# A change to a kernel

A Trainium2 kernel in raw Bass. Each change is traced through the code before it is run; then its result is given, and at the end why.

## The inputs

The reference program's inputs, by name, type and shape:

~~~text
x: float32 [32, 32, 512]
ctx_1024: float32 [32, 257, 512]
mask_1x1xSxS2_ik0: int32 [1, 1, 32, 257]
L0_xattn_Wq: float32 [512, 512]
L0_xattn_bq: float32 [512]
L0_xattn_Wk: float32 [512, 512]
L0_xattn_bk: float32 [512]
L0_xattn_Wv: float32 [512, 512]
L0_xattn_bv: float32 [512]
L0_xattn_Wo: float32 [512, 512]
L0_xattn_bo: float32 [512]
L0_attn_Wq: float32 [512, 512]
L0_attn_bq: float32 [512]
L0_attn_Wk: float32 [512, 512]
L0_attn_bk: float32 [512]
L0_attn_Wv: float32 [512, 512]
L0_attn_bv: float32 [512]
L0_ffn_W1: float32 [8, 512, 2048]
L0_ffn_W2: float32 [8, 2048, 512]
L0_ffn_Wg: float32 [512, 8]
L0_ffn_bg: float32 [8]
~~~

## The kernel

This version passes the check below. Parts that the changes do not touch are left out, as marked.

~~~python
from contextlib import ExitStack
from itertools import count
import concourse.bass as bass
from concourse import mybir
F32 = mybir.dt.float32
F16 = mybir.dt.float16
I32 = mybir.dt.int32
U32 = mybir.dt.uint32
ALU = mybir.AluOpType
ACT = mybir.ActivationFunctionType
AX_X = mybir.AxisListType.X
P = 128
B, S, D = 32, 32, 512
L = 257
H = 16
DK = D // H
KC = D // P
HC = P // DK
T = B * S
NT = T // P
PB = 2
STEPS = B // PB
# ... lines 23 to 28 stand in the diff
CB = CAP - P
ROUNDS = -(-T // CAP)
PIECES = 8
NF = D // 2
HT = NT // 2
EPS = 1e-5
SX = 2.0 ** 8
SW = 2.0 ** 12
# ... lines 37 to 44 left out
def perceiver_block(nc, i, out):
    ctx = ExitStack()
    with ctx:
        def sem(name):
            return ctx.enter_context(nc.semaphore(name))
        KB = 1024
# ... lines 51 to 57 stand in the diff
            n = 2 if dt == F16 else 4
            for x in shape:
                n *= x
            return n
        def view(off, shape, dt, parts=P):
# ... lines 63 to 75 left out
            def take(self, shape, dt, parts=P):
                v = view(self.at, shape, dt, parts)
                self.at += -(-size(shape, dt) // 32) * 32
                assert self.at <= self.end, (self.at, self.end)
                return v
# ... lines 81 to 83 left out
        ident16 = keep.take([P], F16)
# ... lines 85 to 95 left out
        recip = keep.take([PAIRS], F32)
# ... lines 97 to 122 left out
        ab = [keep.take([2, 2, 4], F16) for _ in range(2)]
        xa = Region(28 * KB, 204 * KB)
        q_off = xa.at
        qT = [xa.take([KC, T], F16) for _ in range(2)]
        wk_off = xa.at
        wk = [xa.take([KC, D], F16) for _ in range(2)]
        wv = [xa.take([KC, D], F16) for _ in range(2)]
        wo_off = xa.at
        wo = [xa.take([KC, D], F16) for _ in range(2)]
        attT = [xa.take([KC, T], F16) for _ in range(2)]
        lnT = attT
        stage_off = xa.at
        ctx_stage = [xa.take([KC, PB * LM], F32) for _ in range(2)]
        ctx_hl = [[xa.take([KC, PB * LM], F16) for _ in range(2)] for _ in range(2)]
        wq = ctx_hl[1]
        kT_off = xa.at
        kT = [xa.take([KC, PB, L + 1], F16) for _ in range(2)]
        v_hl = [xa.take([PB * 2, D], F16) for _ in range(2)]
        q_bd = [xa.take([KC, PB, P], F16) for _ in range(2)]
# ... lines 142 to 153 stand in the diff
        klast = [xa.take([KC, B], F16) for _ in range(2)]
        ctxl_stage = xa.take([KC, B], F32)
        ctxl = [xa.take([KC, B], F16) for _ in range(2)]
        bk_col = xa.take([KC], F32)
        bv_col = xa.take([KC], F32)
        mask_int = view(sm_off, [L], I32)
# ... lines 160 to 166 left out
        assert wt_off >= xa.at
# ... lines 168 to 182 left out
        dft = [fa.take([2, 2, NF], F16) for _ in range(2)]
        idft = fa.take([KC, NF], F32)
# ... lines 185 to 188 left out
        spec = [[fa.take([KC, D], F32) for _ in range(2)] for _ in range(3)]
# ... lines 190 to 204 left out
        hid_hl = [ea.take([FC, CAP], F16) for _ in range(2)]
        hid_f = [ea.take([2, CAP], F32) for _ in range(4)]
        xs = ea.take([KC, 2, CAP], F16)
        yT = ea.take([KC, CAP], F32)
        y_rows = [ea.take([D], F32), ea.take([D], F32, parts=CB)]
# ... lines 210 to 219 stand in the diff
        e_landed0 e_landed1 e_landed2 e_landed3 e_hi e_lo perm_done xs_ps xs_done h_ps gelu_done h_hi h_lo
        y_ps y_done yt_ps y_out ids_done rows_landed scattered shifted ranks_moved""".split()
        s = {n: sem(n) for n in names}
        def from_zero(count):
            return max(count, 0) if isinstance(count, int) else count
# ... lines 225 to 232 left out
        def _(sp):
# ... lines 234 to 238 left out
            for src, dst in ((i["ident16"], ident16), (i["bq"], bq_col), (i["bk"], bk_col),
# ... lines 240 to 251 left out
            sp.dma_start(ctx_stage[0], i["ctx_t"][0]).then_inc(s["ctx_landed0"], 16)
            sp.wait_ge(s["w_lo"], 2)
            sp.dma_start(ctx_stage[1], i["ctx_t"][1]).then_inc(s["ctx_landed1"], 16)
# ... lines 255 to 262 left out
            sp.wait_ge(s["last_lo"], 2)
            for n in range(2):
                sp.dma_start(i["vlast_dram"][n], vlast[n]).then_inc(s["vlast_stored"], 16)
            sp.wait_ge(s["vlast_stored"], 32)
            for rows, n in ((0, 0), (PAIRS, 0), (2 * PAIRS, 1), (3 * PAIRS, 1)):
# ... lines 268 to 279 stand in the diff
            sp.dma_start(idft, i["idft"]).then_inc(s["idft_landed"], 16)
            def load_piece(e, n, done):
                sp.wait_ge(s["e_lo"], done)
                src = i["w1"] if n < 4 else i["w2"]
                sp.dma_start(e_stage[n % 4], src[bass.ds(e * 4 + n % 4, 1)].rearrange("a p x -> p (a x)")
                             ).then_inc(s[f"e_landed{n % 4}"], 16)
            sp.wait_ge(s["fold_ps"], 3 * KC)
            sp.wait_ge(s["pv_free"], STEPS * PB)
            for n in range(PIECES):
                load_piece(0, n, from_zero(n - 3))
            sp.wait_ge(s["x2_done"], NT)
            sp.dma_start(i["x2_dram"].rearrange("(t p) d -> p t d", p=P), x_tok).then_inc(s["x2_stored"], 16)
            def rest_of_round(r):
                with sp.Fori(1, E) as e:
# ... lines 294 to 297 left out
            with sp.If(sp.value_load(more_rounds[0:1, 0:1], min_val=0, max_val=1) > 0):
                with sp.Fori(1, ROUNDS) as r:
# ... lines 300 to 303 left out
        def _(pool):
            g = nc.gpsimd
            def power(n):
                ts = slice(LN_GROUPS[n][0], LN_GROUPS[n][-1] + 1)
# ... lines 308 to 313 left out
            g.memset(vl_cur, 0.0).then_inc(s["last_zero"], 1)
            for n in range(KC * 2):
                pool.wait_ge(s["q_f32"], n + 1)
                half, c = divmod(n, KC)
                g.tensor_copy(qT[0][:, c, half * D:(half + 1) * D], q_f[n % 2]).then_inc(s["q_hi"], 1)
# ... lines 319 to 332 stand in the diff
                    pool.wait_ge(s["pv_ps"], from_zero(st * 2 - 2))
                    pool.sem_inc(s["pool_waits"], 1)
                    g.tensor_tensor(vl_cur[0:LAST_ROWS],
# ... lines 336 to 347 stand in the diff
                    for n in range(2):
                        for b in range(PB):
                            g.tensor_tensor(q_bd[n][:, :, b, :].rearrange("p c (r q) -> p c r q", r=HC),
                                            qT[n][:, :, bass.ds(st * (PB * S) + b * S, S)].unsqueeze(2)
                                            .broadcast_to((P, KC, HC, S)),
                                            own_head.unsqueeze(1).unsqueeze(3).broadcast_to((P, KC, HC, S)), ALU.mult)
                        last = g.tensor_copy(kT[n][:, :, :, LM], klast[n][:, :, bass.ds(st * PB, PB)])
                    last.then_inc(s["q_ready"], 1)
                if prev:
                    pool.wait_ge(s["pv_free"], st * 2)
                    pool.sem_inc(s["pool_waits"], 1)
                    for n in range(2):
# ... lines 360 to 370 stand in the diff
            with pool.Fori(1, STEPS // 2 - 1) as k:
                for par in range(2):
                    step(k * 2 + par)
            step(STEPS - 2)
            weight_sums(2)
            step(STEPS - 1)
            step(STEPS, cur=False)
            def l2_lo(t):
                pool.wait_ge(s["l2_hi"], t + 1)
                g.tensor_tensor(l2_tile(1, t), l2_f[:, t, :], l2_tile(0, t), ALU.subtract).then_inc(s["l2_lo"], 1)
# ... lines 381 to 390 left out
            def scatter(n):
                pool.wait_ge(s["y_out"], n + 1)
                pool.sem_inc(s["pool_waits"], 1)
# ... lines 394 to 398 left out
            def expert(n, prev=True):
                for k in range(FC // 2):
                    pool.wait_ge(s["gelu_done"], n * 8 + k + 1)
                    pool.sem_inc(s["pool_waits"], 1)
# ... lines 403 to 407 left out
                pool.sem_inc(s["pool_waits"], 1)
# ... lines 409 to 412 left out
            def round_(r):
# ... lines 414 to 418 left out
                pool.sem_inc(s["pool_waits"], 1)
# ... lines 420 to 425 left out
        def _(act):
            a = nc.scalar
            def hi(dst, src, scale):
                return a.activation(dst, src, ACT.Copy, scale=scale)
            def weight_hi(dst, src, landed):
                act.wait_ge(s[landed], 16)
                hi(dst[0], src, SW).then_inc(s["w_hi"], 1)
# ... lines 433 to 440 left out
            for n in range(KC * 2):
# ... lines 442 to 446 left out
                act.wait_ge(s["q_lo"], from_zero(n - 1))
                c = n % KC
                a.activation(q_f[n % 2], (BC, BD)[n % 2][:], ACT.Identity, bias=bq_scaled[:, c:c + 1],
                             scale=1.0 / SW).then_inc(s["q_f32"], 1)
                if n == 4:
                    act.wait_ge(s["ctxl_landed"], 16)
                    hi(ctxl[0], ctxl_stage, SX).then_inc(s["ctxl_split"], 1)
                    act.wait_ge(s["ab_split"], 1)
                    hi(ab[0], ab_sd, SW).then_inc(s["ab_split"], 1)
                    weight_hi(wv, wv_stage, "wv_landed")
                if n == 5:
                    weight_hi(wo, wo_stage, "wo_landed")
                if n == 6:
                    act.wait_ge(s["ctx_landed0"], 16)
                    hi(ctx_hl[0][0], ctx_stage[0], SX).then_inc(s["split_hi"], 1)
            act.wait_ge(s["last_ps"], 1)
            hi(klast[0], BE[:, 0:KC * B].rearrange("p (c b) -> p c b", c=KC), SK / (SX * SW)).then_inc(s["last_hi"], 1)
            act.wait_ge(s["last_ps"], 2)
            hi(vlast[0], BF[0:B, :], 1.0 / SW).then_inc(s["last_hi"], 1)
            def mixing_weights_hi(k, n):
# ... lines 467 to 469 left out
                hi(wt[k][n][0], (wt_sum[k], wt_b[k])[n], SW).then_inc(s["wt_hi"], 1)
            def fold_hi(n):
                act.wait_ge(s["fold_ps"], n + 1)
                hi(wf[n // KC][0][:, n % KC, :], FOLD_BANKS[n % 4][:], SF / (SW * SW)).then_inc(s["fold_hi"], 1)
            def step(st, par, landed, cur=True, prev=True, nxt=True, mixing=None):
                n0 = st * 8
# ... lines 476 to 482 stand in the diff
                        fold_hi(2 * c + 1)
# ... lines 484 to 490 stand in the diff
                    act.wait_ge(s["s_neg"], m * 2 + 1 + b)
                    for j in range(b * KC, b * KC + KC):
                        a.activation(sm[:, j, :], sm[:, j, :], ACT.Exp, bias=neg_max[:, j:j + 1],
                                     scale=ISD / (SX * SK), accum_out=score_sums[:, j:j + 1]
                                     ).then_inc(s["exp_done"], 1)
# ... lines 496 to 520 stand in the diff
                if prev:
                    act.wait_ge(s["att_copied"], from_zero(st - 1))
                    for b in range(PB):
                        act.wait_ge(s["pv_ps"], st * 2 - 1 + b)
                        for r in range(HC):
                            rows = slice(r * DK, (r + 1) * DK)
                            last = hi(att_st[0][rows, :, b, :],
                                      (BG, BH)[b][rows, :].rearrange("p (c x) -> p c x", c=KC)[:, :, r * S:(r + 1) * S],
                                      1.0 / SP_)
                        last.then_inc(s["pv_hi"], 1)
# ... lines 531 to 534 left out
                if cur:
                    exp(st, 0)
                v_hi(2)
                if cur:
                    p_hi(st, 0)
                v_hi(3)
            step(0, 0, 16, prev=False)
# ... lines 542 to 549 left out
            hi(dft_bias, BG[:, 0:KC * 4].rearrange("p (c m) -> p c m", c=KC), 1.0 / (SW * SW)).then_inc(s["abias_done"], 1)
            def piece_hi(n, k):
                act.wait_ge(s[f"e_landed{k % 4}"], n * 32 + (16 * (k // 4) + 16))
                hi(w_hl[k][0], e_stage[k % 4], SG if k < 4 else S2).then_inc(s["e_hi"], 1)
            tokens_hi(ln1T_tile, NT, 0)
            act.wait_ge(s["abias_done"], 1)
            def l2_split(t):
# ... lines 557 to 560 left out
                hi(l2_tile(0, t), l2_f[:, t, :], 1.0).then_inc(s["l2_hi"], 1)
# ... lines 562 to 565 left out
            for n, (m, c, half) in enumerate(SPEC_ORDER):
# ... lines 567 to 573 left out
                if n == 18:
                    act.wait_ge(s["gate_landed"], 16 * 8)
                    hi(wg_hl[0], wg_stage, SG).then_inc(s["wg_split"], 1)
# ... lines 577 to 596 left out
            def expert(n, nxt=True):
                for k in range(FC // 2):
                    act.wait_ge(s["h_ps"], n * 8 + k + 1)
                    act.wait_ge(s["h_lo"], from_zero(n * 8 + k - 3))
# ... lines 601 to 608 left out
                for c in range(KC):
                    act.wait_ge(s["y_ps"], n * 4 + c + 1)
                    hi(yT[:, c, :], (BC, BD)[c % 2][:, 0:CAP], 1.0 / (S2 * SH)).then_inc(s["y_done"], 1)
# ... lines 612 to 626 left out
        def _(dve):
            v = nc.vector
            chain = count(1)
            def lo(dst, src, scale, h):
                return v.scalar_tensor_tensor(dst, src, scale, h, ALU.mult, ALU.subtract)
            def variances(ts, scale=1.0):
# ... lines 633 to 636 left out
                v.tensor_scalar(var_eps[:, ts[0]:ts[-1] + 1], mean_var[:, ts[0]:ts[-1] + 1, 1], EPS, scale, ALU.add,
                                ALU.mult).then_inc(s["ln_var"], 1)
            def normalise(n, dst):
                dve.wait_ge(s["ln_rstd"], n + 1)
                for t in LN_GROUPS[n]:
                    v.tensor_scalar(dst[:, t, :], x_tok[:, t, :], mean_var[:, t, 0:1], rstd[:, t:t + 1],
                                    ALU.subtract, ALU.mult).then_inc(s["ln_out"], 1)
# ... lines 644 to 648 left out
            def weight_lo(n, w, src):
                dve.wait_ge(s["w_hi"], n + 1)
                lo(w[1], src, SW, w[0]).then_inc(s["w_lo"], 1)
# ... lines 652 to 662 left out
            v.tensor_scalar(bq_scaled, bq_col, SX, None, ALU.mult).then_inc(s["bq_done"], 1)
# ... lines 664 to 668 left out
            v.tensor_scalar(k_bias[0], bk_all, SK, None, ALU.mult).then_inc(s["chain_dve"], 1)
# ... lines 670 to 672 left out
            def query_lo(n):
                half, c = divmod(n, KC)
                cols = slice(half * D, (half + 1) * D)
                dve.wait_ge(s["q_hi"], n + 1)
                v.tensor_tensor(qT[1][:, c, cols], q_f[n % 2], qT[0][:, c, cols], ALU.subtract).then_inc(s["q_lo"], 1)
# ... lines 678 to 683 left out
            v.tensor_scalar(bv_bc[0], bv_all, SW, None, ALU.mult).then_inc(s["chain_dve"], 1)
# ... lines 685 to 688 left out
            v.tensor_tensor(ab_sd[:, 1], ab_stage[:, 0], ab_stage[:, 1], ALU.subtract).then_inc(s["ab_split"], 1)
# ... lines 690 to 692 left out
            lo(ctxl[1], ctxl_stage, SX, ctxl[0]).then_inc(s["ctxl_split"], 1)
            dve.wait_ge(s["ab_split"], 2)
            lo(ab[1], ab_sd, SW, ab[0]).then_inc(s["ab_split"], 1)
# ... lines 696 to 700 left out
            lo(ctx_hl[0][1], ctx_stage[0], SX, ctx_hl[0][0]).then_inc(s["split_lo"], 1)
            query_lo(7)
            dve.wait_ge(s["last_hi"], 1)
            lo(klast[1], BE[:, 0:KC * B].rearrange("p (c b) -> p c b", c=KC), SK / (SX * SW), klast[0]
               ).then_inc(s["last_lo"], 1)
            dve.wait_ge(s["last_hi"], 2)
            lo(vlast[1], BF[0:B, :], 1.0 / SW, vlast[0]).then_inc(s["last_lo"], 1)
            dve.wait_ge(s["bias_landed"], 16)
            dve.wait_ge(s["bias_ps"], 1)
            v.scalar_tensor_tensor(bias_tile, BG[:], 1.0 / (SW * SW), bo_bc, ALU.mult, ALU.add
                                   ).then_inc(s["bias_done"], 1)
            def mixing_weights_lo(k, n):
                dve.wait_ge(s["wt_hi"], 2 * k + n + 1)
                lo(wt[k][n][1], (wt_sum[k], wt_b[k])[n], SW, wt[k][n][0]).then_inc(s["wt_lo"], 1)
            def fold_lo(n):
                dve.wait_ge(s["fold_hi"], n + 1)
                lo(wf[n // KC][1][:, n % KC, :], FOLD_BANKS[n % 4][:], SF / (SW * SW), wf[n // KC][0][:, n % KC, :]
                   ).then_inc(s["fold_free"], 1)
            def step(st, par, cur=True, prev=True, nxt=True, mixing=None):
                n0 = st * 8
# ... lines 721 to 727 stand in the diff
                        fold_lo(2 * c + 1)
# ... lines 729 to 735 stand in the diff
                def scores(j):
                    bank = (BC, BD)[j % 2]
                    dve.wait_ge(s["s_ps"], n0 + j + 1)
                    v.scalar_tensor_tensor(sm[:, j, :], bank[:, 0:L], bank[:, L:L + 1], mask_bias,
                                           ALU.add, ALU.add).then_inc(s["s_free"], 1)
                def maxima(b):
                    js = slice(b * KC, b * KC + KC)
                    dve.wait_ge(s["s_free"], n0 + 4 + 4 * b)
                    v.reduce_max(row_max[:, js], sm[:, js, :], AX_X).then_inc(s["s_max"], 1)
                    dve.wait_ge(s["s_max"], st * 2 + 1 + b)
                    v.tensor_scalar(neg_max[:, js], row_max[:, js], -ISD / (SX * SK), None, ALU.mult
                                    ).then_inc(s["s_neg"], 1)
                def reciprocals(m, b):
                    js = slice(b * KC, b * KC + KC)
                    dve.wait_ge(s["exp_done"], m * 8 + 4 + 4 * b)
                    v.tensor_scalar(sums_scaled[:, js], score_sums[:, js], 1.0 / SP_, None, ALU.mult
                                    ).then_inc(s["sums_sc"], 1)
                    dve.wait_ge(s["sums_sc"], m * 2 + 1 + b)
                    v.reciprocal(recip[:, js], sums_scaled[:, js]).then_inc(s["recip_done"], 1)
# ... lines 755 to 780 stand in the diff
                k_lo(3)
                if mixing is not None:
                    mixing_weights_lo(mixing, 0)
                if prev:
                    for b in range(PB):
                        dve.wait_ge(s["pv_hi"], st * 2 - 1 + b)
                        for r in range(HC):
                            rows = slice(r * DK, (r + 1) * DK)
                            last = lo(att_st[1][rows, :, b, :],
                                      (BG, BH)[b][rows, :].rearrange("p (c x) -> p c x", c=KC)[:, :, r * S:(r + 1) * S],
                                      1.0 / SP_, att_st[0][rows, :, b, :])
                        last.then_inc(s["pv_free"], 1)
                v_lo(0)
# ... lines 794 to 800 stand in the diff
                    scores(1)
                v_lo(1)
                if cur:
                    scores(2)
# ... lines 805 to 810 left out
                if cur:
# ... lines 812 to 815 left out
                if cur:
                    p_lo(st, 0)
            step(0, 0, prev=False)
            step(1, 1, mixing=0)
            with dve.Fori(1, STEPS // 2 - 1) as k:
# ... lines 821 to 825 left out
            def x1(t):
                dve.wait_ge(s["wo_ps"], t + 1)
                v.scalar_tensor_tensor(x_tok[:, t, :], (BE, BF, BA, BB)[t % 4][:], 1.0 / (SX * SW), x_tok[:, t, :],
                                       ALU.mult, ALU.add).then_inc(s["x1_done"], 1)
# ... lines 830 to 846 left out
            def piece_lo(n, k):
                dve.wait_ge(s["e_hi"], n * 8 + k + 1)
                lo(w_hl[k][1], e_stage[k % 4], SG if k < 4 else S2, w_hl[k][0]).then_inc(s["e_lo"], 1)
            rr, ii, ri, ir = (bind_sums[:, n] for n in range(4))
            a1, a2, b2 = (lhs_bind[:, n] for n in range(3))
            def bind(half, parity):
# ... lines 853 to 857 left out
                v.tensor_tensor(prod, k_, v_, ALU.mult).then_inc(s["products"], 1)
# ... lines 859 to 862 left out
                v.tensor_tensor(prod[:, 1], k_[:, 1], v_[:, 0], ALU.mult).then_inc(s["products"], 1)
# ... lines 864 to 896 left out
            def x2(t):
                bank = (BA, BB, BE, BF)[t % 4]
                even, odd = bank[:, 0:NF], bank[:, NF:D]
                both = x_tok[:, t, :].rearrange("p (h n) -> p h n", h=2)
# ... lines 901 to 905 left out
                v.tensor_tensor(both[:, 1], both[:, 1], odd, ALU.subtract).then_inc(s["x2_done"], 1)
                dve.wait_ge(s["x2_done"], t + 1)
                return v.bn_stats(stats[:, t, :], x_tok[:, t, :])
            def l2_lo(t):
                dve.wait_ge(s["l2_hi"], t + 1)
                v.tensor_tensor(l2_tile(1, t), l2_f[:, t, :], l2_tile(0, t), ALU.subtract).then_inc(s["l2_lo"], 1)
# ... lines 912 to 927 left out
            lo(wg_hl[1], wg_stage, SG, wg_hl[0]).then_inc(s["wg_split"], 1)
# ... lines 929 to 931 left out
            for n, (t, u) in ((5, LN_GROUPS[5]), (6, LN_GROUPS[6])):
# ... lines 933 to 936 left out
                if n == 5:
                    dve.wait_ge(s["ln_rstd"], n + 1)
                    v.scalar_tensor_tensor(shift[:, t:u + 1], mean_var[:, t:u + 1, 0], -1.0, rstd[:, t:u + 1],
                                           ALU.mult, ALU.mult).then_inc(s["l2_shift"], 1)
# ... lines 941 to 950 left out
            v.scalar_tensor_tensor(
                logits, BC[:, 0:NT * E].rearrange("p (t e) -> p t e", e=E), 1.0 / (SX * SG), by_tile(bg_bc),
                ALU.mult, ALU.add).then_inc(s["chain_dve"], 1)
# ... lines 954 to 958 left out
            v.tensor_tensor(score, is_max, by_tile(rank_order), ALU.mult).then_inc(s["chain_dve"], 1)
# ... lines 960 to 964 left out
            v.scalar_tensor_tensor(slot_of, BD[:, 0:NT * E].rearrange("p (t e) -> p t e", e=E), 1.0, onehot16,
                                   ALU.add, ALU.mult).then_inc(s["chain_dve"], 1)
# ... lines 967 to 982 left out
            def rows_out(n):
# ... lines 984 to 986 left out
                v.tensor_tensor(y_rows[1], BF[0:CB, :], x2_rows[1], ALU.add).then_inc(s["y_out"], 1)
# ... lines 988 to 1017 left out
            def round_(r, first):
                slots(r * E, 0)
                if first:
                    dve.wait_ge(s["count_ps"], 1)
                    v.reduce_max(most, BE[:, 0:E], AX_X).then_inc(s["chain_dve"], 1)
# ... lines 1023 to 1052 left out
        def _(pe):
            m = nc.tensor
            def product(out_ap, pairs):
                pairs = list(pairs)
# ... lines 1057 to 1059 left out
            def split_product(out_ap, w, x, wi, xi):
                return product(out_ap, [(u[wi(c)], z[xi(c)]) for c in range(KC) for u, z in hl_passes(w, x)])
            def transpose_tokens(base, src, half):
                for t in range(half * HT, (half + 1) * HT):
                    pe.wait_ge(s["ln_out"], base + t + 1)
                    pe.wait_ge(s["tr_free"], from_zero(base + t - 3))
# ... lines 1066 to 1068 left out
            def queries(ns):
                for n in ns:
                    half, c = divmod(n, KC)
                    pe.wait_ge(s["q_f32"], from_zero(n - 1))
                    split_product((BC, BD)[n % 2][:], wq, lnT,
                                  lambda k: (slice(None), k, slice(c * P, (c + 1) * P)),
                                  lambda k: (slice(None), k, slice(half * D, (half + 1) * D))).then_inc(s["q_ps"], 1)
# ... lines 1076 to 1097 left out
            for c in range(KC):
                last = split_product(BE[:, c * B:(c + 1) * B], wk, ctxl,
                                     lambda k: (slice(None), k, slice(c * P, (c + 1) * P)),
                                     lambda k: (slice(None), k, slice(None)))
            last.then_inc(s["last_ps"], 1)
            split_product(BF[0:B, :], ctxl, wv, lambda k: (slice(None), k, slice(None)),
                          lambda k: (slice(None), k, slice(None))).then_inc(s["last_ps"], 1)
            pe.wait_ge(s["w_lo"], 4)
            split_product(BG[:], bv_bc, wo, lambda k: (slice(None), k, slice(None)),
                          lambda k: (slice(None), k, slice(None))).then_inc(s["bias_ps"], 1)
            def fold(n):
                mm, c = divmod(n, KC)
                if n in (0, 2):
                    pe.wait_ge(s["s_free"], STEPS * 8 - (n == 0))
                if n in (1, 3):
                    pe.wait_ge(s["proj_free"], STEPS * 8 - (n == 1))
                pe.wait_ge(s["fold_free"], from_zero(n - 3))
                for parity in range(2):
                    last = product(FOLD_BANKS[n % 4][:, parity * NF:(parity + 1) * NF],
                                   [(u[:, k, c * P:(c + 1) * P], z[:, parity, k, :]) for k in range(2)
                                    for u, z in hl_passes(wt[mm][parity], dft)])
                last.then_inc(s["fold_ps"], 1)
            def step(st, par, cur=True, prev=True):
# ... lines 1121 to 1128 stand in the diff
                        fold(2 * c)
# ... lines 1130 to 1157 stand in the diff
                    b, c = divmod(j, KC)
                    pe.wait_ge(s["s_free"], from_zero(n0 + j - 1))
                    product((BC, BD)[j % 2][:, 0:L + 1],
                            [(u[:, c, b, :], z[:, c, b, :]) for u, z in hl_passes(q_bd, kT)]
                            ).then_inc(s["s_ps"], 1)
                if cur:
# ... lines 1164 to 1186 stand in the diff
                    pe.wait_ge(s["q_ready"], st + 1)
                    pe.wait_ge(s["proj_free"], n0 + 4)
                    scores(0)
                    scores(1)
                v_proj(1)
                if cur:
# ... lines 1193 to 1195 left out
                if cur:
# ... lines 1197 to 1199 left out
                if cur:
                    scores(6)
                    scores(7)
            step(0, 0, prev=False)
            step(1, 1)
            with pe.Fori(1, STEPS // 2 - 1) as k:
# ... lines 1206 to 1210 left out
            pe.wait_ge(s["dft_landed"], 32)
            step(STEPS, 0, cur=False)
            pe.wait_ge(s["ab_split"], 3)
            pe.wait_ge(s["pv_free"], STEPS * PB - 1)
# ... lines 1215 to 1220 left out
            pe.wait_ge(s["att_copied"], STEPS)
            for t in range(NT):
                pe.wait_ge(s["x1_done"], from_zero(t - 3))
                if t == 2:
                    pe.wait_ge(s["fold_free"], 3 * KC)
                split_product((BE, BF, BA, BB)[t % 4][:], attT, wo,
                              lambda k: (slice(None), k, slice(t * P, (t + 1) * P)),
                              lambda k: (slice(None), k, slice(None))).then_inc(s["wo_ps"], 1)
# ... lines 1229 to 1234 left out
            def spectra(ns):
                for n in ns:
                    mm, c, half = SPEC_ORDER[n]
                    pe.wait_ge(s["spec_done"], from_zero(n - 1))
                    split_product((BC, BD)[n % 2][:], wf[mm], ln1T[half],
                                  lambda k: (slice(None), k, slice(c * P, (c + 1) * P)),
                                  lambda k: (slice(None), k, slice(None))).then_inc(s["spec_ps"], 1)
            def back(t, parity):
                pe.wait_ge(s["x2_done"], from_zero(t - 3))
# ... lines 1244 to 1247 left out
            def gate_transpose(t):
                pe.wait_ge(s["l2_lo"], t + 1)
                pe.wait_ge(s["lt_done"], from_zero(t - 1))
                bank = (BG, BH)[t % 2][:].bitcast(F16)
                for n in range(2):
                    for c in range(KC):
                        slot = n * KC + c
# ... lines 1255 to 1266 left out
            pe.wait_ge(s["idft_landed"], 16)
# ... lines 1268 to 1296 left out
            product(BE[:, 0:E], [(ones16, onehot16[:, k, :]) for k in range(NT)]).then_inc(s["count_ps"], 1)
            def gather(n, c):
                bank = (BG, BH)[c % 2]
                pe.wait_ge(s["perm_done"], 2 * n + 2)
                pe.wait_ge(s["xs_done"], from_zero(n * 4 + c - 1))
# ... lines 1302 to 1318 left out
            def expert(n, prev=True, nxt=True):
                pe.wait_ge(s["xs_done"], n * 4 + 4)
                for k in range(FC // 2):
                    pe.wait_ge(s["e_lo"], n * 8 + k // 2 + 1)
                    pe.wait_ge(s["gelu_done"], from_zero(n * 8 + k - 1))
# ... lines 1324 to 1335 left out
                for c in range(KC):
                    pe.wait_ge(s["e_lo"], n * 8 + 5 + c)
                    pe.wait_ge(s["y_done"], from_zero(n * 4 + c - 1))
# ... lines 1339 to 1361 left out
def host_constants():
# ... lines 1363 to 1373 left out
    hi = fs.astype(np.float16)
    dft16 = np.stack([hi, (fs - hi).astype(np.float16)])
# ... lines 1376 to 1402 left out
    last = c[:, LM].reshape(B, KC, P).transpose(2, 1, 0)
# ... lines 1404 to 1431 left out
~~~

## The check

Each version is built for the chip and then run in the instruction-level simulator with its race detector on. The run must end, and the outputs must be finite and agree with the reference within bounds. A version can fail by a data race, a semaphore race, a deadlock, NaN or inf, wrong values, a read of memory that it has not written, or a refusal by the build. The simulator fills memory that was never written with NaN and refuses most reads of bytes that still belong to an earlier tile.

## Change 1, to the kernel above

~~~diff
--- before.py
+++ after.py
@@ -23,6 +23,7 @@
 LAST_ROWS = 4 * PB * (D // P)
 LM = 256
 PAIRS = PB * KC
+P_BLOCKS = 2 * KC * LM // P + 1
 E, FF = 8, 2048
 FC = FF // P
 CAP = 160
@@ -51,7 +52,7 @@
         arena = ctx.enter_context(nc.sbuf_tensor("arena", [P, 204 * KB // 4], F32))
         banks = [ctx.enter_context(nc.psum_tensor(f"bank{n}", [P, 512], F32)) for n in range(8)]
         BA, BB, BC, BD, BE, BF, BG, BH = banks
-        proj_banks = (BA, BB)
+        proj_banks = (BA, BB, BE, BF)
         TR_BANKS = (BE, BF, BG, BH)
         FOLD_BANKS = (BC, BA, BD, BB)
         def size(shape, dt):
@@ -142,12 +143,12 @@
         sm_off = xa.at
         sm = xa.take([PAIRS, L], F32)
         p_off = xa.at
-        p_all = xa.take([2, PAIRS, L + 1], F16)
-        p_hl = [p_all[:, n] for n in range(2)]
+        p_rows = [xa.take([P_BLOCKS * P], F16) for _ in range(PB)]
+        p_hl = [[z[:, n * KC * LM:(n + 1) * KC * LM].rearrange("p (c x) -> p c x", c=KC) for z in p_rows] for n in range(2)]
+        p_last = [z[:, 2 * KC * LM:2 * KC * LM + LAST_ROWS].rearrange("p (r n j) -> p r n j", r=2, n=2) for z in p_rows]
         pt_off = xa.at
-        pT = xa.take([PB, 2, 2, KC, P], F16)
-        p_last = xa.take([P], F16)
-        pT_last = xa.take([P], F16)
+        pT = [xa.take([P_BLOCKS, P], F16) for _ in range(PB)]
+        p_last_f = xa.take([PAIRS], F32)
         vl_all = xa.take([STEPS, P], F16, parts=LAST_ROWS)
         vl_cur = xa.take([PAIRS, P], F16)
         att_st = [xa.take([KC, PB, S], F16) for _ in range(2)]
@@ -210,10 +211,10 @@
         x2_rows = [ea.take([D], F32), ea.take([D], F32, parts=CB)]
         names = """x_landed0 x_landed1 x_landed2 ident_landed consts_landed wq_landed wk_landed wv_landed wo_landed ctxl_landed bias_landed
         ctx_landed0 ctx_landed1 dft_landed idft_landed wt_landed0 wt_landed1 wt_landed2 ab_landed out_landed
-        vlast_stored vl_landed last_zero p_last_ready
+        vlast_stored vl_landed last_zero last_f32 last_f16 p_last_ready pt_landed0 pt_landed1
         ln_var ln_rstd ln_out tr_ps tr_hi tr_free w_hi w_lo bq_done q_ps q_f32 q_hi q_lo ctxl_split last_ps last_hi last_lo
         bias_ps bias_done x_biased proj_ps proj_hi proj_free split_hi split_lo s_ps s_free s_max s_neg exp_done
-        sums_sc recip_done p_hi p_lo q_ready vl_ready pt_ps pt_dve pt_act pv_ps pv_hi pv_free att_copied
+        sums_sc recip_done p_hi p_lo q_ready vl_ready pv_ps pv_hi pv_free att_copied
         wo_ps x1_done fold_ps fold_hi fold_free wt_sums ab_split abias_ps abias_done wt_hi wt_lo spec_ps spec_done
         products unbound irfft_ps x2_done chain_dve chain_pool pool_waits
         gate_landed l2_shift l2_normal x2_stored wg_split l2_hi l2_lo lt_ps lt_done logits_ps onehot_done rank_ps count_ps routed
@@ -268,12 +269,21 @@
                 sp.dma_start(vl_all[rows:rows + PAIRS],
                              i["vlast_dram"][n].rearrange("(t b) (c x) -> (b c) t x", b=PB, c=KC)
                              ).then_inc(s["vl_landed"], 16)
-            with sp.Fori(1, STEPS // PB) as k:
-                for par in range(2):
-                    st = k * 2 + par
-                    sp.wait_ge(s["split_lo"], from_zero(st - 1))
-                    sp.dma_start(ctx_stage[par], i["ctx_t"][bass.ds(st, 1)].rearrange("a p c t -> p (a c) t")
-                                 ).then_inc(s[f"ctx_landed{par}"], 16)
+            def p_transposed(m):
+                for b in range(PB):
+                    sp.wait_ge(s["p_lo"], m * 8 + (4 + 4 * b))
+                    sp.wait_ge(s["p_last_ready"], m * 2 + (1 + b))
+                    if m > 0:
+                        sp.wait_ge(s["pv_ps"], m * 2 - 1 + b)
+                    sp.dma_start_transpose(pT[b], p_rows[b]).then_inc(s[f"pt_landed{b}"], 16)
+            def load_ctx(st, par):
+                sp.wait_ge(s["split_lo"], st - 1)
+                sp.dma_start(ctx_stage[par], i["ctx_t"][st]).then_inc(s[f"ctx_landed{par}"], 16)
+            load_ctx(2, 0)
+            for m in range(STEPS):
+                p_transposed(m)
+                if m + 3 < STEPS:
+                    load_ctx(m + 3, (m + 1) % 2)
             sp.wait_ge(s["split_lo"], STEPS)
             for n in range(2):
                 sp.dma_start(dft[n], i["dft16"][n]).then_inc(s["dft_landed"], 16)
@@ -319,14 +329,28 @@
             pool.wait_ge(s["q_lo"], KC * 2)
             pool.wait_ge(s["last_lo"], 1)
             pool.wait_ge(s["bias_done"], 1)
-            g.memset(p_last, 0.0).then_inc(s["last_zero"], 1)
-            pool.wait_ge(s["last_zero"], 2)
+            for b in range(PB):
+                g.memset(p_rows[b][:, 2 * KC * LM:], 0.0).then_inc(s["last_zero"], 1)
+            pool.wait_ge(s["last_zero"], 3)
             def weight_sums(k):
                 pool.wait_ge(s[f"wt_landed{k}"], 16)
                 pool.wait_ge(s["wt_lo"], 2 * k)
                 g.tensor_tensor(wt_sum[k], wt_a[k], wt_b[k], ALU.add).then_inc(s["wt_sums"], 1)
                 pool.wait_ge(s["wt_sums"], 2 * k + 1)
                 g.tensor_tensor(wt_b[k], wt_a[k], wt_b[k], ALU.subtract).then_inc(s["wt_sums"], 1)
+            def last_keys(m, b):
+                js = slice(b * KC, b * KC + KC)
+                pool.wait_ge(s["recip_done"], m * 2 + (1 + b))
+                pool.sem_inc(s["pool_waits"], 1)
+                g.tensor_tensor(p_last_f[:, js], sm[:, js, LM], recip[:, js], ALU.mult).then_inc(s["last_f32"], 1)
+                pool.wait_ge(s["last_f32"], m * 2 + (1 + b))
+                pool.sem_inc(s["pool_waits"], 1)
+                both = p_last_f[:, js].unsqueeze(1).broadcast_to((P, 2, KC))
+                g.tensor_copy(p_last[b][:, :, 0, js], both).then_inc(s["last_f16"], 1)
+                pool.wait_ge(s["last_f16"], m * 2 + (1 + b))
+                pool.sem_inc(s["pool_waits"], 1)
+                g.tensor_tensor(p_last[b][:, :, 1, js], both, p_last[b][:, :, 0, js], ALU.subtract
+                                ).then_inc(s["p_last_ready"], 1)
             def step(st, cur=True, prev=True):
                 if prev:
                     pool.wait_ge(s["vl_landed"], 64)
@@ -336,12 +360,7 @@
                                     vl_all[:, bass.ds(st - 1, 1), :].broadcast_to((LAST_ROWS, PAIRS, P)),
                                     diag.unsqueeze(2).broadcast_to((LAST_ROWS, PAIRS, P)), ALU.mult
                                     ).then_inc(s["vl_ready"], 1)
-                    pool.wait_ge(s["p_lo"], st * 8)
-                    pool.wait_ge(s["pt_ps"], from_zero(st * 5 - 7))
-                    pool.sem_inc(s["pool_waits"], 1)
-                    g.tensor_copy(p_last[:, 0:LAST_ROWS].rearrange("p (r j) -> p r j", r=2),
-                                  p_all[:, :, :, LM].rearrange("p h j -> p (h j)").unsqueeze(1)
-                                  .broadcast_to((P, 2, 2 * PAIRS))).then_inc(s["p_last_ready"], 1)
+                    last_keys(st - 1, 1)
                 if cur:
                     pool.wait_ge(s["s_ps"], st * PAIRS)
                     pool.sem_inc(s["pool_waits"], 1)
@@ -360,11 +379,14 @@
                         last = g.tensor_copy(attT[n][:, :, bass.ds(st * (PB * S) - PB * S, PB * S)],
                                              att_st[n].rearrange("p c b q -> p c (b q)"))
                     last.then_inc(s["att_copied"], 1)
+                if cur and prev:
+                    last_keys(st, 0)
             step(0, prev=False)
             pool.wait_ge(s["bias_done"], 1)
             pool.wait_ge(s["ln_out"], NT)
             g.tensor_tensor(x_tok, x_tok, bias_tile.unsqueeze(1).broadcast_to((P, NT, D)), ALU.add
                             ).then_inc(s["x_biased"], 1)
+            last_keys(0, 0)
             weight_sums(0)
             step(1)
             weight_sums(1)
@@ -476,7 +498,7 @@
                 def k_hi(c):
                     if cur:
                         act.wait_ge(s["proj_ps"], n0 + c + 1)
-                        hi(kT[0][:, c, :, 0:LM], proj_banks[c % 2][:].rearrange("p (b x) -> p b x", b=PB),
+                        hi(kT[0][:, c, :, 0:LM], proj_banks[c][:].rearrange("p (b x) -> p b x", b=PB),
                            SK / (SX * SW)).then_inc(s["proj_hi"], 1)
                     else:
                         fold_hi(2 * c)
@@ -484,7 +506,7 @@
                 def v_hi(t):
                     if cur:
                         act.wait_ge(s["proj_ps"], n0 + 5 + t)
-                        hi(v_hl[0][:, t, :], proj_banks[t % 2][:], 1.0 / SW).then_inc(s["proj_hi"], 1)
+                        hi(v_hl[0][:, t, :], proj_banks[t][:], 1.0 / SW).then_inc(s["proj_hi"], 1)
                     else:
                         fold_hi(8 + t)
                 def exp(m, b):
@@ -496,25 +518,17 @@
                 def p_hi(m, b):
                     act.wait_ge(s["recip_done"], m * 2 + 1 + b)
                     for j in range(b * KC, b * KC + KC):
-                        hi(p_hl[0][:, j, 0:L], sm[:, j, :], recip[:, j:j + 1]).then_inc(s["p_hi"], 1)
-                def pt_copy(b):
-                    act.wait_ge(s["pt_ps"], st * 5 - 5 + (2, 5)[b])
-                    a.activation(pT[:, b, 1].rearrange("p h c x -> p (h c x)"), BF[:].bitcast(F16), ACT.Copy
-                                 ).then_inc(s["pt_act"], 1)
+                        hi(p_hl[0][b][:, j - b * KC, :], sm[:, j, 0:LM], recip[:, j:j + 1]).then_inc(s["p_hi"], 1)
                 if prev:
                     exp(st - 1, 1)
                 k_hi(0)
                 if prev:
                     p_hi(st - 1, 1)
                 k_hi(1)
-                if prev:
-                    pt_copy(0)
                 if nxt:
                     act.wait_ge(s[f"ctx_landed{1 - par}"], landed)
                     hi(ctx_hl[1 - par][0], ctx_stage[1 - par], SX).then_inc(s["split_hi"], 1)
                 k_hi(2)
-                if prev:
-                    pt_copy(1)
                 k_hi(3)
                 if mixing is not None:
                     mixing_weights_hi(mixing, 0)
@@ -721,7 +735,7 @@
                 def k_lo(c):
                     if cur:
                         dve.wait_ge(s["proj_hi"], n0 + c + 1)
-                        lo(kT[1][:, c, :, 0:LM], proj_banks[c % 2][:].rearrange("p (b x) -> p b x", b=PB),
+                        lo(kT[1][:, c, :, 0:LM], proj_banks[c][:].rearrange("p (b x) -> p b x", b=PB),
                            SK / (SX * SW), kT[0][:, c, :, 0:LM]).then_inc(s["proj_free"], 1)
                     else:
                         fold_lo(2 * c)
@@ -729,7 +743,7 @@
                 def v_lo(t):
                     if cur:
                         dve.wait_ge(s["proj_hi"], n0 + 5 + t)
-                        lo(v_hl[1][:, t, :], proj_banks[t % 2][:], 1.0 / SW, v_hl[0][:, t, :]
+                        lo(v_hl[1][:, t, :], proj_banks[t][:], 1.0 / SW, v_hl[0][:, t, :]
                            ).then_inc(s["proj_free"], 1)
                     else:
                         fold_lo(8 + t)
@@ -755,26 +769,16 @@
                 def p_lo(m, b):
                     for j in range(b * KC, b * KC + KC):
                         dve.wait_ge(s["p_hi"], m * 8 + 1 + j)
-                        v.scalar_tensor_tensor(p_hl[1][:, j, 0:L], sm[:, j, :], recip[:, j:j + 1],
-                                               p_hl[0][:, j, 0:L], ALU.mult, ALU.subtract
+                        v.scalar_tensor_tensor(p_hl[1][b][:, j - b * KC, :], sm[:, j, 0:LM], recip[:, j:j + 1],
+                                               p_hl[0][b][:, j - b * KC, :], ALU.mult, ALU.subtract
                                                ).then_inc(s["p_lo"], 1)
-                def pt_copy(b):
-                    dve.wait_ge(s["pt_ps"], st * 5 - 5 + (1, 4)[b])
-                    v.tensor_copy(pT[:, b, 0].rearrange("p h c x -> p (h c x)"), BE[:].bitcast(F16)
-                                  ).then_inc(s["pt_dve"], 1)
                 if prev:
                     reciprocals(st - 1, 1)
                 k_lo(0)
                 if prev:
                     p_lo(st - 1, 1)
                 k_lo(1)
-                if prev:
-                    pt_copy(0)
                 k_lo(2)
-                if prev:
-                    dve.wait_ge(s["pt_ps"], st * 5 - 2)
-                    v.tensor_copy(pT_last, BH[:, 0:P // 2].bitcast(F16)).then_inc(s["pt_dve"], 1)
-                    pt_copy(1)
                 if nxt:
                     dve.wait_ge(s["split_hi"], st + 2)
                     lo(ctx_hl[1 - par][1], ctx_stage[1 - par], SX, ctx_hl[1 - par][0]).then_inc(s["split_lo"], 1)
@@ -794,7 +798,9 @@
                 if mixing is not None:
                     mixing_weights_lo(mixing, 1)
                 if cur:
-                    if not prev:
+                    if prev:
+                        dve.wait_ge(s["last_f32"], st * 2)
+                    else:
                         dve.wait_ge(s["x_biased"], 1)
                         dve.wait_ge(s["vlast_stored"], 32)
                     scores(0)
@@ -1121,8 +1127,8 @@
                 n0 = st * 8
                 def k_proj(c):
                     if cur:
-                        pe.wait_ge(s["proj_free"], from_zero(n0 + c - 1))
-                        split_product(proj_banks[c % 2][:], wk, ctx_hl[par],
+                        pe.wait_ge(s["proj_free"], from_zero(n0 + c - 3))
+                        split_product(proj_banks[c][:], wk, ctx_hl[par],
                                       lambda k: (slice(None), k, slice(c * P, (c + 1) * P)),
                                       lambda k: (slice(None), k, slice(None))).then_inc(s["proj_ps"], 1)
                     else:
@@ -1130,28 +1136,19 @@
                         fold(2 * c + 1)
                 def v_proj(t):
                     if cur:
-                        pe.wait_ge(s["proj_free"], n0 + 3 + t)
-                        split_product(proj_banks[t % 2][:], ctx_hl[par], wv,
+                        pe.wait_ge(s["proj_free"], n0 + 1 + t)
+                        split_product(proj_banks[t][:], ctx_hl[par], wv,
                                       lambda k: (slice(None), k, slice(t * P, (t + 1) * P)),
                                       lambda k: (slice(None), k, slice(None))).then_inc(s["proj_ps"], 1)
                     else:
                         fold(8 + t)
-                def p_transposes(b):
-                    for kt in range(2):
-                        bank = (BE, BF)[kt][:].bitcast(F16)
-                        for n in range(2):
-                            for c in range(KC):
-                                slot = n * KC + c
-                                last = m.transpose(bank[:, slot * P:(slot + 1) * P],
-                                                   p_hl[n][:, b * KC + c, kt * P:(kt + 1) * P], ident16)
-                        last.then_inc(s["pt_ps"], 1)
                 def attention(b):
                     for c in range(KC):
                         cols = slice(c * P, (c + 1) * P)
                         j = b * KC + c
-                        pairs = [(v_hl[u][:, b * 2 + kt, cols], pT[:, b, kt, z, c, :])
+                        pairs = [(v_hl[u][:, b * 2 + kt, cols], pT[b][:, (z * KC + c) * 2 + kt, :])
                                  for kt in range(2) for u, z in ((0, 0), (0, 1), (1, 0))]
-                        pairs.append((vl_cur[:, j, :], pT_last))
+                        pairs.append((vl_cur[:, j, :], pT[b][:, P_BLOCKS - 1, :]))
                         last = product((BG, BH)[b][:, cols], pairs)
                     last.then_inc(s["pv_ps"], 1)
                 def scores(j):
@@ -1164,23 +1161,15 @@
                     pe.wait_ge(s["split_lo"], st + 1)
                 k_proj(0)
                 k_proj(1)
-                if prev:
-                    pe.wait_ge(s["p_lo"], st * 8 - 4)
-                    p_transposes(0)
+                if not prev:
+                    pe.wait_ge(s["last_lo"], 2)
                 k_proj(2)
-                if prev:
-                    pe.wait_ge(s["p_last_ready"], st)
-                    pe.wait_ge(s["pv_free"], from_zero(st * 2 - 2))
-                    m.transpose(BH[:, 0:P // 2].bitcast(F16), p_last, ident16).then_inc(s["pt_ps"], 1)
-                    pe.wait_ge(s["pt_dve"], st * 3 - 2)
-                    pe.wait_ge(s["pt_act"], st * 2 - 1)
-                    p_transposes(1)
                 k_proj(3)
                 if prev:
                     pe.wait_ge(s["vl_ready"], st)
+                    pe.wait_ge(s["pv_free"], from_zero(st * 2 - 2))
                     for b in range(PB):
-                        pe.wait_ge(s["pt_dve"], st * 3 - 1 + b)
-                        pe.wait_ge(s["pt_act"], st * 2 - 1 + b)
+                        pe.wait_ge(s[f"pt_landed{b}"], st * 16)
                         attention(b)
                 v_proj(0)
                 if cur:
~~~

### Trace

1. Hunks in order.
 - `P_BLOCKS` = 2·4·256/128+1 = 17.
 - `proj_banks` grows from BA, BB to BA, BB, BE, BF.
 - SBUF: `p_all`, one `pT`, `p_last` and `pT_last` become two `p_rows`, two `pT` and `p_last_f`, with `p_last` as views.
 - Semaphores: `pt_ps`, `pt_dve`, `pt_act` go; `last_f32`, `last_f16`, `pt_landed0/1` come.
 - SP: the ctx loop is unrolled and interleaved with `p_transposed(m)`, m = 0..15, ahead of the dft loads.
 - Pool: memsets of the tails, new `last_keys`, the old `p_last` copy removed.
 - ACT and DVE: `pt_copy` removed, bank index c or t, new `p_hl` shapes, a `last_f32` wait before scores.
 - PE: four-bank waits, transposes removed, attention reads `pT[b]` after `pt_landed{b}`.

2. Space. Before: 8256 (`p_all`) + 8192 + 256 + 256 = 16960 bytes. After: 2·4352 + 2·4352 + 32 = 17440. Growth is 480 bytes; no sum of the region's total is formed.

3. Does the block order agree? `p_rows[b]` column is n·1024 + c·256 + x, so block (n·4+c)·2+kt holds keys kt·128 onward. Attention reads `pT[b][:, (z * KC + c) * 2 + kt, :]`, the same index. Block 16 starts at column 2048, with row r·16+n·8+j, matching the `vl_all` rows at 0, 8 (n=0) and 16, 24 (n=1). Columns from 2080 on, and the js of the other b, are zero from the memset, whose three increments of `last_zero` are awaited as 3.

4. Is the DMA transpose legal? F16, 128 partitions, destination in SBUF, issued from SP: this fits the Trainium skill's DMA page (2-byte, HWDGE, partition count a multiple of 16). Both transposes come from SP, so there is a single transposing stream and the page's cross-stream corruption does not arise. Whether the builder takes the three-dimensional destination is not shown.

5. Projection banks. `v_proj(t)` waits `n0 + 1 + t`, which is `k_lo(t)` of the same bank. `k_proj(c)` waits n0+c−3 = (n0−8)+4+c+1, the previous `v_lo(c)`. In step 0, BE and BF still hold the last-token results; `if not prev: pe.wait_ge(s["last_lo"], 2)` stands before `k_proj(2)`. Attention uses BG and BH and waits `pv_free` st·2−2. No conflict appears.

6. Can `pT[b]` be overwritten while attention reads it? For m=5, b=0, SP waits `pv_ps` ≥ 9; attention of step 5 (data m=4) gives count 4·2+1 = 9. That orders the reuse. It also means the earlier `pt_landed{b}` increments have all been awaited by PE, so two transfers never share one semaphore in flight. PE waits st·16, which is (m+1)·16.

7. Can scores overwrite `sm` before Pool has read key LM? In step st DVE waits `last_f32` ≥ 2·st, the count after `last_keys(st-1, 1)`. Pool reaches that from `recip_done` 2·st, posted at the top of the DVE step. `p_last_f`, `p_last[b]` and `p_hl` are rewritten only after `recip_done` of the new m, which follows scores, which follow attention and its `pt_landed` waits. Ordered.

8. SP in a middle trip, m=5. `p_lo` ≥ 48 is posted by DVE in step 6 after `k_lo(0)`; that `k_lo(0)` needs `proj_ps` of step 6, which PE produces without waiting for SP's transpose. Then `load_ctx(8, 0)` waits `split_lo` 7, posted in step 5, and is needed only in step 7. Progress holds.

9. SP in the last trips: does the same hold for m=15? `p_transposed(15)` with b=1 waits `p_lo` ≥ 15·8+8 = 128 before issuing. The dft loads come after the whole loop: `sp.wait_ge(s["split_lo"], STEPS)` and then `sp.dma_start(dft[n], i["dft16"][n]).then_inc(s["dft_landed"], 16)`. Previously the loop held only ctx loads, so SP reached the dft loads at `split_lo` 16, with no dependence on `p_lo`.

10. Who posts `p_lo` 125 to 128? `p_lo(st - 1, 1)` with st = 16, in the step with `cur=False`. Its order on DVE is `reciprocals(st - 1, 1)`, `k_lo(0)`, then `p_lo`. With `cur` false, `k_lo(0)` is `fold_lo(0)` and `fold_lo(1)`, waiting `fold_hi` 1 and 2. DVE is a strict FIFO, so `p_lo(15, 1)` cannot pass them. ACT is alike: `exp(15, 1)`, `k_hi(0)` = `fold_hi(0)`, `fold_hi(1)`, then `p_hi(15, 1)`. `fold_hi(0)` waits `fold_ps` 1.

11. Who posts `fold_ps`? PE's `fold`, called inside `step(STEPS, 0, cur=False)`. Directly before that call stands `pe.wait_ge(s["dft_landed"], 32)`. The printed increments of `dft_landed` are the two 16s of step 9, so 32 needs both loads.

12. Closing the chain: PE waits `dft_landed` 32; SP issues those loads only after `p_lo` 128; DVE posts that only after `fold_hi` 2; ACT posts that only after `fold_ps` 2; PE posts `fold_ps` only after the `dft_landed` wait. Every edge is a blocking wait on an in-order stream. The DVE and ACT calls for step 16 are in left-out lines, but `p_lo(15, 1)` has no other printed place than a step with st=16, and a `cur` call there would project a seventeenth batch pair that PE, at `cur=False`, never produces.

13. Remaining places. `fold(1)` on BA waits `proj_free` 127, after BA's last release at 125. Semaphores grow by one in net. Pool's `last_keys(15, 0)` runs in `step(STEPS - 1)` and `last_keys(15, 1)` in the final step, so `p_last_ready` reaches 32 and adds no further cycle.

14. Weighing. Steps 3 to 8 show data and ordering sound through steps 0 to 15. The cycle of step 12 is certain on every schedule and strikes at entry to the seventeenth step. A refusal of the transpose's operand form is only possible. Forecast: the run stops in a deadlock, with PE waiting on `dft_landed`, SP on `p_lo`, DVE on `fold_hi` and ACT on `fold_ps`.

Verdict before the run: it deadlocks (chance of passing: 4 in 100).

### Result

The version deadlocked.

~~~text
DeadlockException: Deadlock detected!
simulate(): machine quiescent with 29 timeline(s) still parked — deadlock:
  core 0 I-1577: parked on SemWait { wait: SyncWait { sync_type: semaphore, id: 170, ant_name: Some("fold_ps"), wait_mode: sem_ge_imm, wait_value: Some(1), wait_reg: None }, receive_overhead_ns: 8 }
  core 0 I-250: parked on SemWait { wait: SyncWait { sync_type: semaphore, id: 161, ant_name: Some("p_lo"), wait_mode: sem_ge_imm, wait_value: Some(128), wait_reg: None }, receive_overhead_ns: 0 }
  core 0 I-2874: parked on SemWait { wait: SyncWait { sync_type: semaphore, id: 171, ant_name: Some("fold_hi"), wait_mode: sem_ge_imm, wait_value: Some(1), wait_reg: None }, receive_overhead_ns: 7 }
[cut]
~~~

## Trying a fix

Step 12 found this cycle: `p_lo` 128 is SP's wait, `fold_ps` 1 ACT's and `fold_hi` 1 DVE's; PE's `dft_landed` line must lie in the cut part. The dft loads must precede `p_transposed(15)`; before `p_transposed(14)`, SP's waits follow posting order.

~~~diff
--- before.py
+++ after.py
@@ -282,10 +282,11 @@
             load_ctx(2, 0)
             for m in range(STEPS):
+                if m == STEPS - 2:
+                    sp.wait_ge(s["split_lo"], STEPS)
+                    for n in range(2):
+                        sp.dma_start(dft[n], i["dft16"][n]).then_inc(s["dft_landed"], 16)
                 p_transposed(m)
                 if m + 3 < STEPS:
                     load_ctx(m + 3, (m + 1) % 2)
-            sp.wait_ge(s["split_lo"], STEPS)
-            for n in range(2):
-                sp.dma_start(dft[n], i["dft16"][n]).then_inc(s["dft_landed"], 16)
             sp.dma_start(idft, i["idft"]).then_inc(s["idft_landed"], 16)
             def load_piece(e, n, done):
~~~

`split_lo` 16 is posted in step 14, after `p_lo` 112 and before the counts that `p_transposed(14)` needs, so SP gets through and PE can fold. The last ctx load comes at m=12, and the stage is released by `split_lo` 16 as before the change. Counts and space stay. What remains is a fault that the deadlock hid in step 16 or later: a race over left-out overlays, or wrong values. Chance of passing: 85 in 100.

The patched version passed the check.

The pass confirms that the cycle is gone and that no race or wrong value showed behind it; the patched version was not run on a chip. "The dft loads must precede `p_transposed(15)`" is too strict: only the `p_lo` 128 wait of b = 1 closes the cycle, as b = 0 waits for 124, posted in step 15. The patch cures the fault, and every transposing DMA stays.

## Why change 1 failed

The deciding rule comes from the code: blocking waits on in-order streams form a closed loop. The kernel before had the same PE wait on `dft_landed`, but its SP reached the dft loads with no wait on `p_lo`. A chip would hang too; the Trainium skill's page on debugging hangs lists unsatisfiable semaphore waits as a cause.

The trace in hindsight. Steps 9 to 12 decided it, and they hold. Step 12 inferred the ACT and DVE calls for step 16, which stand in left-out lines; the parked waits agree with that inference. Step 3 miscounts in passing: the memsets of the `p_rows` tails give two of the three `last_zero` increments, and the memset of `vl_cur` gives the other; the wait for 3 covers all of them. Step 4 left open whether the builder takes the transpose's destination form; the patched version passed with it, so that doubt is settled for the build and the simulator. The patched version also keeps the bank, `sm` and `pT` orderings of steps 5 to 7.

To carry over. When a new blocking wait is put into an in-order issuing stream, list every later instruction on that stream whose result or count other work waits for, such as a load, and check, up to the last trip, that the work posting the awaited count does not itself need one of those, directly or through other engines.
